# A change to a kernel

A Trainium2 kernel in raw Bass. Each change is traced through the code before it is run; then its result is given, and at the end why.

## The inputs

From the reference program:

~~~python
kernel_name = 'mk_vit_tower_postln_d1_tok_img256_r4_6442ec'
~~~

The reference program's inputs, by name, type and shape:

~~~text
x: float32 [32, 1, 224, 224]
L0_tok_W: float32 [64, 49]
L0_tok_b: float32 [64]
L0_tok_pos: float32 [1, 1024, 64]
L0_attn_Wq: float32 [64, 64]
L0_attn_bq: float32 [64]
L0_attn_Wk: float32 [64, 64]
L0_attn_bk: float32 [64]
L0_attn_Wv: float32 [64, 64]
L0_attn_bv: float32 [64]
L0_attn_Wo: float32 [64, 64]
L0_attn_bo: float32 [64]
L0_ffn_gate_w: float32 [64, 8]
L0_ffn_gate_b: float32 [8]
L0_ffn_w1: float32 [8, 64, 256]
L0_ffn_b1: float32 [8, 256]
L0_ffn_w2: float32 [8, 256, 64]
L0_ffn_b2: float32 [8, 64]
~~~

## The kernel

This version passes the check below. Parts that the changes do not touch are left out, as marked.

~~~python
from contextlib import ExitStack
import numpy as np
import concourse.bass as bass
from concourse import mybir
F32 = mybir.dt.float32
F32R = mybir.dt.float32r
BF16 = mybir.dt.bfloat16
U32 = mybir.dt.uint32
ALU = mybir.AluOpType
ACT = mybir.ActivationFunctionType
AX = mybir.AxisListType
NB = 32
S = 1024
D = 64
PATCH = 49
P = 128
NT = S // P
T = NB * S
E = 8
FF = 256
CAP = -(-5 * T // (4 * E))
EPS = 1e-5
FAR = float(1 << 20)
FMAX = 3.4028235e38
ROW = D + 2
KTOK = D + 1 + PATCH
KA = D + 1
CG = D + E
GH = CG + 2
GP = D - 1 + GH
GT = CG + 1
HALF = 512
HB = FF // P
W1C = FF + 1
W2C = HB * D + HB
UNIT = 256
UT = UNIT // P
PAIRS = 2
CT = PAIRS * UT
REGION = T + UNIT
DUMMY = E * REGION
SLOTS = DUMMY + UNIT
BIG = float(1 << 19)
PACK = 1 << 19
NC = (NB * S // UNIT + E) // 4
HOST = [*range(6, NB + 1)]
INSIDE = len(HOST)
def image_of(c):
    if c < INSIDE:
        return (HOST[c] - 3) // 2 * 2
    for n in (NB - 4, NB - 2):
        if c < n - 1:
            return n
    return NB - 1
IMAGE = [image_of(c) for c in range(NC)]
TABLES = sorted(set(IMAGE))
TAKEN = [4 * IMAGE.count(n) for n in TABLES]
STARTS = [sum(TAKEN[:i]) for i in range(len(TABLES))]
UNITS = sum(TAKEN)
LEFT = max(TAKEN)
LAST = IMAGE.index(NB - 1)
NBUF = 3
NOUT = 4
WIDE = (P, P, 1, E, E, NT, E, E * E, LEFT, E, E + 1)
DEEP = (KTOK, D, D, D, E, 1, KA)
def build(nc, x, posT, wqk, wide, deep, w1, w2, out):
    slots = nc.dram_tensor("slots", (SLOTS, ROW), F32, kind="Internal").ap()
    with ExitStack() as ctx:
        def sb(name, shape, dt=F32):
            return ctx.enter_context(nc.sbuf_tensor(name, shape, dt))
        def ps(name, shape):
            return ctx.enter_context(nc.psum_tensor(name, shape, F32))
        def sem(name):
            return ctx.enter_context(nc.semaphore(name))
        def views(tile, widths):
            at, parts = 0, []
            for w in widths:
                parts.append(tile[:, at:at + w])
                at += w
            return parts
# ... lines 81 to 185 left out
        b_rs = sb("b_rs", [P, NT])
        b_o = sb("b_o", [P, NOUT, NT, D])
        b_ix = sb("b_ix", [P, NOUT, NT], U32)
        p_misc = ps("p_misc", [P, 2, HALF])
        p_sm = ps("p_sm", [P, 2, HALF])
        p_st = ps("p_st", [P, 2, HALF])
        p_u = ps("p_u", [P, 2, HALF])
        def flat(t):
            return t[:, :, :].rearrange("p a b -> p (a b)")
        def tiles(t, w):
            return t[:, :, 0:4 * w].rearrange("p a (t c) -> p a t c", c=w)
        def four(ap):
            return ap.rearrange("p (a t) c -> p a t c", a=2)
        def per_token(ap, n):
            return ap.unsqueeze(2).broadcast_to([P, NT, n])
        def per_column_e(ap, n):
            return ap.unsqueeze(1).broadcast_to([P, n, E])
        def per_column(ap, n):
            return ap.unsqueeze(1).broadcast_to([P, NT, n])
        def unit_rows(at):
            return slots[bass.ds(at, UNIT), :].rearrange("(p j) w -> p j w", j=UT)
        out_rows = out.rearrange("b s d -> (b s) d")
        turned = tiles(p_misc, GT)
        p_pos = p_sm[:, 1, 0:NT * E].rearrange("p (j e) -> p j e", e=E)
        p_cnt = p_sm[:, 1, NT * E:NT * E + E]
        def banks(c):
            if c < INSIDE:
                return p_misc[:, 0, :], (p_misc, p_misc), p_misc[:, 0, :]
            return p_st[:, 0, :], (p_misc, p_u), p_sm[:, 0, :]
        def back_place(c):
            return p_misc[:, 1, :] if c < INSIDE and HOST[c] < NB else p_st[:, 1, :]
        def turned_back(c):
            return back_place(c).rearrange("p (j u d) -> p u j d", j=CT, d=D)
        w_loaded = sem("w_loaded")
        x_loaded = [sem(f"x_loaded{i}") for i in range(2)]
        spread_qk = [sem(f"spread_qk{i}") for i in range(3)]
        spread_r = [sem(f"spread_r{i}") for i in range(2)]
        free_stored = sem("free_stored")
        table_step = sem("table_step")
        table_ready = sem("table_ready")
        scattered = [sem(f"scattered{i}") for i in range(2)]
        const_set = sem("const_set")
        pool_set = sem("pool_set")
        setup_v = sem("setup_v")
        setup_p = sem("setup_p")
        raw_loaded = sem("raw_loaded")
        xh_ready = sem("xh_ready")
        xl_ready = sem("xl_ready")
        qk_done = sem("qk_done")
        hi_ready = sem("hi_ready")
        lo_ready = sem("lo_ready")
        v_done = sem("v_done")
        v_ready = sem("v_ready")
        sm_done = sem("sm_done")
        max_done = sem("max_done")
        mt_done = sem("mt_done")
        shift_ready = sem("shift_ready")
        st_done = sem("st_done")
        exp_done = sem("exp_done")
        pv_done = sem("pv_done")
        u_ready = sem("u_ready")
        turn_done = sem("turn_done")
        tail_v = sem("tail_v")
        t_ready = sem("t_ready")
        tail_g = sem("tail_g")
        uc_ready = sem("uc_ready")
        sq_ready = sem("sq_ready")
        vs_ready = sem("vs_ready")
        rstd_ready = sem("rstd_ready")
        gap_ready = sem("gap_ready")
        ex_ready = sem("ex_ready")
        oh_ready = sem("oh_ready")
        pos_done = sem("pos_done")
        pos_read = sem("pos_read")
        prob_ready = sem("prob_ready")
        c_loaded = [sem(f"c_loaded{i}") for i in range(NBUF)]
        b_x_ready = sem("b_x_ready")
        b_t_done = sem("b_t_done")
        b_xT_ready = sem("b_xT_ready")
        b_h_done = sem("b_h_done")
        b_relu = sem("b_relu")
        b_y_done = sem("b_y_done")
        b_yT_ready = sem("b_yT_ready")
        b_back_done = sem("b_back_done")
        b_p_ready = sem("b_p_ready")
        b_clip_ready = sem("b_clip_ready")
        b_n_ready = sem("b_n_ready")
        b_num_ready = sem("b_num_ready")
        b_u_ready = sem("b_u_ready")
        b_mu_ready = sem("b_mu_ready")
        b_mm_ready = sem("b_mm_ready")
        b_c_ready = sem("b_c_ready")
        b_sq_ready = sem("b_sq_ready")
        b_vs_ready = sem("b_vs_ready")
        b_sd_ready = sem("b_sd_ready")
        b_rs_ready = sem("b_rs_ready")
        b_o_ready = sem("b_o_ready")
        b_scattered = [sem(f"b_scattered{i}") for i in range(NOUT)]
        set_link = sem("set_link")
        pool_step = sem("pool_step")
        POOL_SET = 2
        GS = 13
        NW = 5
        def of_parity(n, p, per):
            return (per // 2) * n + per - (per // 2) * p
        def run_windows(step, rounds):
            for b in range(-2, NB + 2):
                step(b, b % 6, lambda k: (b + k) // 3, lambda k: 0 <= b + k < NB)
            order = [chunk_of(NB - 1), chunk_of(NB), *range(INSIDE, LAST), None, None, *range(LAST, NC), None, None]
            rounds(zip(order[2:], order[1:], order))
        def chunk_of(b):
            return HOST.index(b) if b in HOST else None
        def max_place(n, j):
            return p_st if isinstance(n, int) and n == 0 and j % 2 else p_sm
        def after(eng, s, value):
            if not isinstance(value, int) or value > 0:
                eng.wait_ge(s, value)
        def wait_apart(eng, s, value):
            if not isinstance(value, int):
                value = eng.lower_val(value)
                eng.wait_ge(w_loaded, 16 * NW)
            if not isinstance(value, int) or value > 0:
                eng.wait_ge(s, value)
        block = ctx.enter_context(nc.Block())
        @block.sync
        def _(sp):
            for dst, src in ((c_deep[:, :], deep), (w_qk[:, :], wqk), (c_wide[:, :], wide),
                             (xt[0:D, 0, :], posT), (xt[0:D, 1, :], posT)):
                sp.dma_start(dst, src).then_inc(w_loaded, 16)
            for p in range(2):
                sp.dma_start(xt[KA:KTOK, p, :], x[p, :, :]).then_inc(x_loaded[p], 16)
            sp.dma_start(xr[KA:KTOK, :], x[1, :, :]).then_inc(raw_loaded, 16)
            def store_free_rows():
                sp.wait_ge(pool_set, POOL_SET)
                for e in range(E + 1):
                    sp.dma_start(unit_rows(e * REGION), free[:, :, :]).then_inc(free_stored, 16)
            def load_patches(n, p):
                sp.wait_ge(v_done, 2 * n - 2)
                sp.wait_ge(w_loaded, 16 * NW)
                sp.dma_start(xt[KA:KTOK, p, :], x[n, :, :]).then_inc(x_loaded[p], 16)
            def load_chunk(c):
                r = c % NBUF
                sp.wait_ge(table_ready, TABLES.index(IMAGE[c]) + 1)
                at, e = [], []
                for u in range(2 * PAIRS):
                    named = sp.value_load(tab[0:1, 2 * PAIRS * c + u:2 * PAIRS * c + u + 1], min_val=0,
                                          max_val=PACK * (E - 1) + DUMMY)
                    at.append((named & (PACK - 1)).with_bounds(min_val=0, max_val=DUMMY))
                    e.append((named >> 19).with_bounds(min_val=0, max_val=E - 1))
                if c == 0:
                    sp.wait_ge(free_stored, 16 * (E + 1))
                for p in range(2):
                    sp.wait_ge(scattered[p], 16 * NT * ((IMAGE[c] + 2 - p) // 2))
                if c >= NBUF:
                    sp.wait_ge(b_u_ready, c - NBUF + 1)
                    sp.wait_ge(b_yT_ready, c - NBUF + 1)
                for k in range(2 * PAIRS):
                    v, u = k // 2, k % 2
                    t = slice(v * UT, (v + 1) * UT)
                    sp.dma_start(b_in[:, r, u, t, :], unit_rows(at[k])).then_inc(c_loaded[r], 16)
                    sp.dma_start(b_w1[u * D:(u + 1) * D, r, v, :],
                                 w1[bass.ds(e[k], 1), :, :].rearrange("a k f -> (a k) f")).then_inc(c_loaded[r], 16)
                    sp.dma_start(b_w2[:, r, v, u, :], w2[bass.ds(e[k], 1), :, :].rearrange("a k f -> (a k) f"))\
                        .then_inc(c_loaded[r], 16)
            def step(b, c, third, has):
                par, tri = c % 2, (c + 2) % 3
                if b == 2:
                    store_free_rows()
                if has(2):
                    made, used = sp.lower_val(b + 3), sp.lower_val(NT * b)
                    sp.wait_ge(hi_ready, made)
                    sp.wait_ge(lo_ready, made)
                    if has(-1):
                        sp.wait_ge(st_done, used)
                    for dst, src in ((mQ[tri][0:D, :], hi[par][0:D, :]), (mQ[tri][D:P, :], hi[par][0:D, :]),
                                     (sK[tri][0:D, :], hi[par][D:P, :]), (sK[tri][D:P, :], lo[par][D:P, :])):
                        sp.dma_start(dst.bitcast(F32), src.bitcast(F32)).then_inc(spread_qk[tri], 16)
                if has(4):
                    sp.wait_ge(xl_ready, b + 4)
                    sp.wait_ge(w_loaded, 16 * NW)
                    sp.dma_start(xr[KA:KTOK, :], x[b + 4, :, :]).then_inc(raw_loaded, 16)
                if chunk_of(b + 1) is not None:
                    load_chunk(chunk_of(b + 1))
                if has(3) and has(0):
                    load_patches(b + 3, 1 - par)
                if has(2):
                    if has(0):
                        sp.wait_ge(st_done, NT * b + NT)
                    for dst, src in ((mR[par][0:D, :], lo[par][0:D, :]), (sR[par][0:D, :], hi[par][D:P, :])):
                        sp.dma_start(dst.bitcast(F32), src.bitcast(F32)).then_inc(spread_r[par], 16)
                if has(3) and has(1) and not has(0):
                    load_patches(b + 3, 1 - par)
            def rounds(alone):
                for c in range(INSIDE, NC):
                    load_chunk(c)
            run_windows(step, rounds)
            for r in range(NOUT):
                sp.wait_ge(b_scattered[r], 16 * NT * len(range(r, NC, NOUT)))
        @block.tensor
        def _(pe):
            pe.wait_ge(w_loaded, 16 * NW)
            pe.wait_ge(setup_v, 1)
            pe.matmul(p_misc[0:D, 0, 0:D], w_v[:, :], w_oTp[:, :], start=True, stop=True)
            pe.matmul(p_misc[0:D, 1, 0:E], c_centre[:, :], w_g[:, :], start=True, stop=True)
            pe.matmul(p_sm[0:D, 0, 0:1], w_oTp[:, :], w_bv[:, :], start=True, stop=True)\
                .then_inc(setup_p, 1)
            pe.wait_ge(setup_v, 2)
            pe.matmul(p_st[0:KA, 0, 0:CG], w_bl[:, :], w_cg[:, :], start=True, stop=True)
            pe.matmul(p_st[:, 1, 0:CG], w_lj[:, :], w_cg[:, :], start=True, stop=True)\
                .then_inc(setup_p, 1)
            pe.matmul(p_u[0:KTOK, 0, 0:2 * D], w_e[:, :], w_qk[:, :], start=True, stop=True)
            pe.wait_ge(setup_v, 3)
            pe.matmul(p_u[0:KTOK, 1, 0:GP], w_e[:, :], w_all[:, :], start=True, stop=True)\
                .then_inc(setup_p, 1)
            pe.wait_ge(setup_v, 4)
            def qk_product(n, p):
                pe.wait_ge(xl_ready, n + 1)
                if isinstance(n, int) and n == 1:
                    pe.wait_ge(lo_ready, 1)
                after(pe, v_ready, 2 * n - 2)
                if chunk_of(n - 3) is not None:
                    pe.wait_ge(b_yT_ready, chunk_of(n - 3) + 1)
                for w, part in ((w_qkh, xh), (w_qkh, xl), (w_qkl, xh)):
                    for a in range(2):
                        last = pe.matmul(p_misc[:, a, :], w[:, :], part[0:KTOK, a * HALF:(a + 1) * HALF],
                                         start=(w is w_qkh and part is xh), stop=(w is w_qkl))
                last.then_inc(qk_done, 1)
            def project(n, p, r, qk_next):
                if r == 0:
                    pe.wait_ge(x_loaded[p], of_parity(n, p, 16))
                    if qk_next:
                        pe.wait_ge(lo_ready, n + 2)
                    after(pe, t_ready, n - 1)
                    if chunk_of(n - 1) is not None:
                        pe.wait_ge(b_xT_ready, chunk_of(n - 1) + 1)
                    if chunk_of(n - 2) is not None:
                        pe.wait_ge(b_p_ready, chunk_of(n - 2) + 1)
                else:
                    pe.wait_ge(v_ready, 2 * n + 1)
                    if chunk_of(n - 1) is not None:
                        pe.wait_ge(b_relu, HB * (chunk_of(n - 1) + 1))
                for j in range(4):
                    t = 4 * r + j
                    last = pe.matmul(p_misc[:, j // 2, (j % 2) * GP:(j % 2 + 1) * GP],
                                     xt[0:KTOK, p, t * P:(t + 1) * P], w_px[:, :], start=True, stop=True)
                last.then_inc(v_done, 1)
            def max_scores(n, t, nth, j):
                if j == 0:
                    pe.wait_ge(spread_qk[t], 64 * nth + 64)
                    after(pe, shift_ready, n)
                    after(pe, pos_read, n - 2)
                after(pe, max_done, j - 1 if isinstance(n, int) and n == 0 else NT * n + j)
                for a, keys in ((0, sK[t]), (1, hi[n % 2])):
                    h = slice(a * D, (a + 1) * D)
                    last = pe.matmul(max_place(n, j)[:, a, :], mQ[t][h, j * P:(j + 1) * P],
                                     keys[h, a * HALF:(a + 1) * HALF], start=True, stop=True)
                last.then_inc(sm_done, 1)
            def max_turn(n, p):
                wait_apart(pe, max_done, NT * n + NT)
                pe.transpose(p_sm[0:NT, 0, 0:P], mx[:, p, :], c_id[:, :]).then_inc(mt_done, 1)
            def scores(n, p, t, k):
                if k == 0:
                    pe.wait_ge(spread_r[p], of_parity(n, p, 32))
                    pe.wait_ge(shift_ready, n + 1)
                after(pe, exp_done, NT * n + k)
                for a in range(2):
                    pe.matmul(p_st[:, a, :], sK[t][:, k * P:(k + 1) * P],
                              mQ[t][:, a * HALF:(a + 1) * HALF], start=True, stop=False)
                for a in range(2):
                    last = pe.matmul(p_st[:, a, :], sR[p][0:D + NT, k * P:(k + 1) * P],
                                     mR[p][0:D + NT, a * HALF:(a + 1) * HALF], start=False, stop=True)
                last.then_inc(st_done, 1)
            def weighted_sum(n, p, r, halves=(0, 1)):
                if r == 0:
                    pe.wait_ge(v_ready, 2 * n + 2)
                    after(pe, u_ready, n)
                pe.wait_ge(exp_done, NT * n + 2 * r + 2)
                for a in halves:
                    for k in (2 * r, 2 * r + 1):
# ... lines 465 to 470 left out
            def turn_sums(n, qk_next):
                pe.wait_ge(u_ready, n + 1)
                if qk_next:
                    pe.wait_ge(lo_ready, n + 4)
                else:
                    after(pe, v_ready, 2 * min(n + 2, NB))
                    if chunk_of(n) is not None:
                        pe.wait_ge(b_yT_ready, chunk_of(n) + 1)
                for j in range(NT):
                    last = pe.matmul(p_misc[:, j // 4, (j % 4) * GT:(j % 4 + 1) * GT],
                                     uu[:, j * P:(j + 1) * P], w_j[:, :], start=True, stop=True)
                last.then_inc(turn_done, 1)
            def rows_turn(c):
# ... lines 484 to 486 left out
                if c < INSIDE:
                    pe.wait_ge(t_ready, min(HOST[c], NB))
                elif c == INSIDE:
                    pe.wait_ge(exp_done, NT * NB)
                else:
                    pe.wait_ge(b_xT_ready, c)
                for j in range(CT):
                    last = pe.transpose(banks(c)[0][:, j * P:(j + 1) * P], b_x[:, j, :], c_id[:, :])
                last.then_inc(b_t_done, 1)
            def turn_back(c):
                place = back_place(c)
                pe.wait_ge(b_yT_ready, c + 1)
                if c >= 1:
                    pe.wait_ge(b_p_ready, c)
                for j in range(CT):
                    last = pe.transpose(place[:, j * P:(j + 1) * P], b_yT[:, j // UT, j % UT * P:(j % UT + 1) * P], c_id[:, :])
                last.then_inc(b_back_done, 1)
            def up(c, f):
                r, place = c % NBUF, banks(c)[1][f]
                if f == 0:
                    pe.wait_ge(b_xT_ready, c + 1)
                    if c < INSIDE:
                        pe.wait_ge(v_ready, min(2 * (HOST[c] + 1) + 1, 2 * NB))
                        after(pe, b_p_ready, c)
                    elif c == INSIDE:
                        pe.wait_ge(t_ready, NB)
                if c < INSIDE and f == 1:
# ... lines 514 to 524 left out
            def down(c):
                r, place = c % NBUF, banks(c)[2]
                pe.wait_ge(b_relu, HB * (c + 1))
                if c < INSIDE:
                    pe.wait_ge(v_ready, min(2 * (HOST[c] + 1) + 2, 2 * NB))
                elif c == INSIDE:
                    pe.wait_ge(shift_ready, NB)
                if c >= 1:
# ... lines 533 to 540 left out
            def positions(n):
                pe.wait_ge(oh_ready, n + 1)
                after(pe, tail_g, GS * n)
                pe.wait_ge(max_done, NT * min(n + 3, NB) if isinstance(n, int) else NT * n + 3 * NT)
                if n in TABLES:
                    pe.matmul(p_cnt, ones16[:, :], acc[:, :], start=True, stop=False)
                    pe.matmul(p_cnt, ones16[:, :], ohs[:, :], start=False, stop=True)
                pe.matmul(p_pos, ones16[:, :], per_column(acc[:, :], E), start=True, stop=False)
                for j in range(NT):
                    pe.matmul(p_pos[:, j:NT, :], id16[:, :],
                              oh[:, j, :].unsqueeze(1).broadcast_to([P, NT - j, E]),
                              start=False, stop=False, skip_group_check=j > 0)
                pe.matmul(p_pos, strict16[:, :], per_column(ohs[:, :], E), start=False, stop=True)\
                    .then_inc(pos_done, 1)
            def step(b, c, third, has):
                par = c % 2
                q = 1 - par
                if has(0):
                    max_turn(b, par)
                if has(-2):
                    positions(b - 2)
                if has(2):
                    qk_product(b + 2, par)
                for k in range(NT):
                    if has(0):
                        scores(b, par, c % 3, k)
                    if has(-1):
                        if k == 0:
                            weighted_sum(b - 1, q, 3)
                        if k == 1:
                            turn_sums(b - 1, has(2))
                    if k == 2 and has(0):
                        weighted_sum(b, par, 0, (0,))
                    m, back = chunk_of(b), chunk_of(b - 1)
                    if m is not None and k == 2:
                        rows_turn(m)
                    if back is not None and b <= NB and k == 2:
                        pe.wait_ge(t_ready, min(b, NB))
                        turn_back(back)
                    if m is not None and k in (4, 5):
                        up(m, k - 4)
                    if m is not None and k == 7:
                        down(m)
                    if has(1):
                        max_scores(b + 1, (c + 1) % 3, third(1), k)
                        if k in (3, 6):
                            project(b + 1, q, k // 6, has(2))
                    if has(0):
                        if k == 2:
                            weighted_sum(b, par, 0, (1,))
                        if k in (4, 5):
                            weighted_sum(b, par, 1, (k - 4,))
                        if k == 7:
                            weighted_sum(b, par, 2)
            def rounds(alone):
                for c, back, _ in alone:
                    if c is not None:
                        rows_turn(c)
                    if back is not None:
                        if back == INSIDE - 1:
                            pe.wait_ge(exp_done, NT * NB)
                        turn_back(back)
                    if c is not None:
                        up(c, 0)
                        up(c, 1)
                        down(c)
            run_windows(step, rounds)
        @block.scalar
        def _(act):
# ... lines 610 to 614 left out
            def qk_high(n, p, t, nth):
                act.wait_ge(qk_done, n + 1)
                if not isinstance(n, int) or n >= 2:
                    act.wait_ge(spread_qk[t], 64 * nth + 64)
                    act.wait_ge(spread_r[p], of_parity(n - 2, p, 32))
                    act.wait_ge(sm_done, NT * n - NT)
                act.activation(hi[p][:, :], flat(p_misc), ACT.Copy).then_inc(hi_ready, 1)
            def split_high(n):
                act.wait_ge(raw_loaded, 16 * n)
                act.wait_ge(qk_done, n)
                act.activation(xh[D:KTOK, :], xr[D:KTOK, :], ACT.Copy).then_inc(xh_ready, 1)
# ... lines 626 to 636 left out
            def exponent(n, k):
                act.wait_ge(st_done, NT * n + k + 1)
                after(act, pv_done, 4 * n + k // 2 - 1)
                act.activation(pT[k % 4][:, :], flat(p_st), ACT.Exp).then_inc(exp_done, 1)
            def u_copy(n):
                act.wait_ge(pv_done, 4 * n + 4)
                after(act, turn_done, n)
                act.activation(uu[:, :], flat(p_u), ACT.Copy).then_inc(u_ready, 1)
            def square(n):
                act.wait_ge(uc_ready, n + 1)
                after(act, vs_ready, n)
                act.activation(sq[:, :, :], uc[:, :, 0:D], ACT.Square).then_inc(sq_ready, 1)
            def gate_exp(n):
                act.wait_ge(gap_ready, n + 1)
                after(act, prob_ready, n)
                act.activation(ex[:, :, :], ld[:, :, :], ACT.Exp).then_inc(ex_ready, 1)
            def rows_beside(c):
                r = c % NBUF
                act.wait_ge(c_loaded[r], 96 * PAIRS * (c // NBUF + 1))
                if c >= 1:
                    act.wait_ge(b_t_done, c)
                act.activation(b_x[:, :, :].rearrange("p j (u d) -> p u j d", d=D), b_in[:, r, :, :, 0:D], ACT.Copy)\
                    .then_inc(b_x_ready, 1)
            def xT_copy(c):
                act.wait_ge(b_t_done, c + 1)
                if c >= 1:
                    act.wait_ge(b_h_done, HB * c)
                act.activation(b_xT[:, :, :].rearrange("p v r -> p (v r)"), banks(c)[0], ACT.Copy)\
                    .then_inc(b_xT_ready, 1)
# ... lines 666 to 675 left out
            def sums_copy(c):
                r = c % NBUF
                act.wait_ge(b_y_done, c + 1)
                if c >= 1:
                    act.wait_ge(b_back_done, c)
                act.activation(b_yT[:, 0, :], banks(c)[2][:, 0:UNIT], ACT.Identity, bias=b_w1[:, r, 0, FF:W1C])
                act.activation(b_yT[:, 1, :], banks(c)[2][:, UNIT:2 * UNIT], ACT.Identity,
                               bias=b_w1[:, r, 1, FF:W1C]).then_inc(b_yT_ready, 1)
            def squares(c):
                act.wait_ge(b_c_ready, c + 1)
                if c >= 1:
                    act.wait_ge(b_vs_ready, c)
                act.activation(b_sq[:, :, :], b_c[:, :, :], ACT.Square).then_inc(b_sq_ready, 1)
            def deviation(c):
                act.wait_ge(b_vs_ready, c + 1)
                if c >= 1:
                    act.wait_ge(b_rs_ready, c)
                act.activation(b_sd[:, :], b_vs[:, :], ACT.Sqrt, bias=b_eps[:, 0:1], scale=1.0 / D)\
                    .then_inc(b_sd_ready, 1)
            def step(b, c, third, has):
                par = c % 2
                q = 1 - par
                m, back, done = chunk_of(b), chunk_of(b - 1), chunk_of(b - 2)
                if has(2):
                    qk_high(b + 2, par, c % 3, third(0))
                if m is not None:
                    rows_beside(m)
                for k in range(NT):
                    if k == 1 and has(-1):
                        u_copy(b - 1)
                    if k == 1 and has(3):
                        split_high(b + 3)
                    if done is not None and b <= NB and k == 2:
                        deviation(done)
                    if has(0):
                        exponent(b, k)
                    if m is not None and k == 2:
                        xT_copy(m)
                    if m is not None and k in (4, 5):
                        rectify(m, k - 4)
                    if k == 3 and has(-1):
                        square(b - 1)
                    if k == 7 and has(-1):
                        gate_exp(b - 1)
                    if k in (3, 6) and has(1):
                        v_copy(b + 1, q, k // 6)
                if m is not None:
                    sums_copy(m)
                if back is not None and b <= NB:
                    squares(back)
            def rounds(alone):
                for c, back, done in alone:
                    if done is not None:
                        deviation(done)
                    if c is not None:
                        rows_beside(c)
                        xT_copy(c)
                        rectify(c, 0)
                        rectify(c, 1)
                        sums_copy(c)
                    if back is not None:
                        squares(back)
            run_windows(step, rounds)
        @block.vector
        def _(dve):
            links = [1]
            def link(ins):
                links[0] += 1
                ins.then_inc(set_link, 1)
                dve.wait_ge(set_link, links[0])
# ... lines 746 to 790 left out
            def split_low(n):
                dve.wait_ge(xh_ready, n + 1)
                dve.wait_ge(qk_done, n)
                dve.tensor_tensor(xl[D:KTOK, :], xr[D:KTOK, :], xh[D:KTOK, :].bitcast(F32), ALU.subtract)\
                    .then_inc(xl_ready, 1)
            def qk_low(n, p, t, nth):
                dve.wait_ge(hi_ready, n + 1)
                if not isinstance(n, int) or n >= 2:
                    dve.wait_ge(spread_qk[t], 64 * nth + 64)
                    dve.wait_ge(spread_r[p], of_parity(n - 2, p, 32))
                dve.tensor_tensor(lo[p][:, :], flat(p_misc), hi[p][:, :].bitcast(F32), ALU.subtract)\
                    .then_inc(lo_ready, 1)
            def row_max(n, p, j):
                dve.wait_ge(sm_done, NT * n + j + 1)
                if j == 0:
                    after(dve, mt_done, n - 1)
                dve.tensor_reduce(mx[:, p, j:j + 1], flat(max_place(n, j)), AX.X, ALU.max).then_inc(max_done, 1)
            def shift(n, p):
                dve.wait_ge(mt_done, n + 1)
                after(dve, st_done, NT * n - NT)
                dve.tensor_tensor(
                    mR[p][D:D + NT, :].rearrange("p (b c) -> p b c", c=P),
                    p_sm[0:NT, 0, 0:P].unsqueeze(1).broadcast_to([NT, NT, P]),
                    c_neg[:, :].unsqueeze(2).broadcast_to([NT, NT, P]), ALU.mult).then_inc(shift_ready, 1)
            TS = 3
            def attend(n, p):
                def step(i, ins):
                    ins.then_inc(tail_v, 1)
                    dve.wait_ge(tail_v, TS * n + i)
# ... lines 820 to 829 left out
            def sum_squares(n):
                dve.wait_ge(sq_ready, n + 1)
                after(dve, rstd_ready, n)
                dve.tensor_reduce(vs[:, :], sq[:, :, :], AX.X, ALU.add).then_inc(vs_ready, 1)
            def gate_step(n, i, ins):
                ins.then_inc(tail_g, 1)
                dve.wait_ge(tail_g, GS * n + i)
            def gate_logits(n):
                dve.wait_ge(rstd_ready, n + 1)
                gate_step(n, 1, dve.tensor_tensor(lg[:, :, :], uc[:, :, D:CG],
                                                  per_token(rstd[:, :], E), ALU.mult))
                gate_step(n, 2, dve.tensor_tensor(lb[:, :, :], lg[:, :, :],
                                                  per_column(c_gb[:, :], E), ALU.add))
                gate_step(n, 3, dve.tensor_reduce(lm[:, :], lb[:, :, :], AX.X, ALU.max))
            def gate_gaps(n):
                after(dve, ex_ready, n)
                dve.tensor_tensor(ld[:, :, :], lb[:, :, :], per_token(lm[:, :], E), ALU.subtract)\
                    .then_inc(gap_ready, 1)
                dve.wait_ge(gap_ready, n + 1)
                gate_step(n, 4, dve.scalar_tensor_tensor(
                    out=pri[:, :, :], in0=ld[:, :, :], scalar=0.0, in1=per_column(c_desc[:, :], E),
                    op0=ALU.is_equal, op1=ALU.mult))
                gate_step(n, 5, dve.tensor_reduce(pm[:, :], pri[:, :, :], AX.X, ALU.max))
            def gate_choice(n):
                gate_step(n, 6, dve.tensor_tensor(oh[:, :, :], pri[:, :, :], per_token(pm[:, :], E),
                                                  ALU.is_equal))
                with nc.allow_low_precision("counts up to 8"):
                    dve.tensor_reduce(ohs[:, :], oh[:, :, :].rearrange("p j e -> p e j"), AX.X, ALU.add)\
                        .then_inc(oh_ready, 1)
            def probability(n, p):
                dve.wait_ge(ex_ready, n + 1)
                gate_step(n, 7, dve.tensor_reduce(se[:, :], ex[:, :, :], AX.X, ALU.add))
                dve.reciprocal(pr[:, :], se[:, :])
            steps = [0]
            def table(ins):
                steps[0] += 1
                ins.then_inc(table_step, 1)
                dve.wait_ge(table_step, steps[0])
            def count_rows():
                table(dve.tensor_tensor(t_cnt[:, :], p_cnt, c_base[:, :], ALU.add))
            def full_units(n):
                last = n == TABLES[-1]
                if last:
                    table(dve.tensor_scalar(t_up[:, :], t_cnt[:, :], float(UNIT - 1), None, ALU.add))
                ends = t_up if last else t_cnt
                table(dve.tensor_scalar(t_f[:, :], ends[:, :], -UNIT, None, ALU.bitwise_and))
                table(dve.tensor_tensor(t_av[:, :], t_f[:, :], c_next[:, 0:E], ALU.subtract))
                if last:
                    table(dve.tensor_tensor(t_s[:, 0:E], t_cnt[:, :], t_av[:, :], ALU.subtract))
                table(dve.tensor_tensor(t_cum[:, :, :], per_column_e(t_av[:, :], E),
                                        c_tri[:, :].rearrange("p (a b) -> p a b", b=E), ALU.mult))
                table(dve.tensor_reduce(t_c[:, :], t_cum[:, :, :], AX.X, ALU.add))
            def unit_experts(n):
                k = TAKEN[TABLES.index(n)]
                table(dve.tensor_tensor(t_ge[:, 0:k, :], c_unit[:, 0:k].unsqueeze(2).broadcast_to([P, k, E]),
                                        per_column_e(t_c[:, :], k), ALU.is_ge))
                table(dve.tensor_reduce(t_e[:, 0:k], t_ge[:, 0:k, :], AX.X, ALU.add))
                table(dve.tensor_scalar(t_ex[:, 0:k], t_e[:, 0:k], float(E - 1), None, ALU.min))
            def unit_places(n):
                i = TABLES.index(n)
                k, at = TAKEN[i], STARTS[i]
                begin, end = (t_s, t_cnt) if n == TABLES[-1] else (c_next, t_f)
                table(dve.tensor_tensor(t_da[:, :], begin[:, 1:E + 1], end[:, :], ALU.subtract))
                table(dve.tensor_tensor(t_rd[:, 0:k, :], t_ge[:, 0:k, :], per_column_e(t_da[:, :], k), ALU.mult))
                table(dve.tensor_reduce(t_r[:, 0:k], t_rd[:, 0:k, :], AX.X, ALU.add))
                table(dve.scalar_tensor_tensor(out=t_rb[:, 0:k], in0=t_r[:, 0:k], scalar=begin[:, 0:1],
                                               in1=c_unit[:, 0:k], op0=ALU.add, op1=ALU.add))
                table(dve.tensor_scalar(t_rc[:, 0:k], t_rb[:, 0:k], float(DUMMY), None, ALU.min))
                dve.scalar_tensor_tensor(out=tab[:, at:at + k], in0=t_ex[:, 0:k], scalar=float(PACK),
                                         in1=t_rc[:, 0:k], op0=ALU.mult, op1=ALU.add).then_inc(table_ready, 1)
            def take_units(n):
                rows_taken = float(UNIT * TAKEN[TABLES.index(n)])
                table(dve.tensor_tensor(t_l[:, :], t_c[:, :], t_av[:, :], ALU.subtract))
                table(dve.tensor_scalar(t_m[:, :], t_c[:, :], rows_taken, None, ALU.min))
                table(dve.scalar_tensor_tensor(out=t_x[:, :], in0=t_l[:, :], scalar=rows_taken, in1=t_m[:, :],
                                               op0=ALU.min, op1=ALU.subtract))
                table(dve.tensor_tensor(c_next[:, 0:E], c_next[:, 0:E], t_x[:, :], ALU.subtract))
            def slot_index(n, p):
                dve.wait_ge(pos_done, n + 1)
                if n in TABLES:
                    count_rows()
                gate_step(n, 8, dve.scalar_tensor_tensor(out=kp[:, :, :], in0=p_pos, scalar=float(CAP),
                                                         in1=oh[:, :, :], op0=ALU.is_le, op1=ALU.mult))
                dve.tensor_tensor(pa[:, :, :], p_pos, per_column(c_slot0[:, :], E), ALU.add)\
                    .then_inc(pos_read, 1)
                dve.wait_ge(pos_read, n + 1)
                gate_step(n, 9, dve.tensor_tensor(pc[:, :, :], pa[:, :, :], oh[:, :, :], ALU.mult))
                gate_step(n, 10, dve.tensor_reduce(si[:, :], pc[:, :, :], AX.X, ALU.add))
                gate_step(n, 11, dve.tensor_reduce(kept[:, :], kp[:, :, :], AX.X, ALU.add))
                after(dve, scattered[p], of_parity(n - 2, p, 16 * NT) if n >= 2 else 0)
                dve.tensor_tensor(rows[:, p, :, D], kept[:, :], pr[:, :], ALU.mult).then_inc(prob_ready, 1)
                gate_step(n, 12, dve.tensor_copy(idx[:, p, :], si[:, :]))
                with nc.allow_low_precision("counts up to 256"):
                    gate_step(n, 13, dve.tensor_tensor(acc[:, :], acc[:, :], ohs[:, :], ALU.add))
            def weigh(c):
                r = c % NBUF
                dve.wait_ge(b_back_done, c + 1)
                if c >= 1:
                    dve.wait_ge(b_num_ready, c)
                dve.tensor_tensor(b_p[:, :, :].rearrange("p (u j) d -> p u j d", u=2), turned_back(c),
                                  b_in[:, r, :, :, D].unsqueeze(3).broadcast_to([P, 2, CT, D]), ALU.mult)\
                    .then_inc(b_p_ready, 1)
            def finite(c):
                dve.wait_ge(b_p_ready, c + 1)
                dve.tensor_scalar(b_fin[:, :, :], b_p[:, :, :], 0.0, 0.0, ALU.mult, ALU.is_equal)
                dve.tensor_scalar(b_pos[:, :, :], b_p[:, :, :], 0.0, 1e4, ALU.max, ALU.min)
            def to_numbers(c):
                if c >= 1:
                    dve.wait_ge(b_u_ready, c)
                dve.tensor_scalar(b_neg[:, :, :], b_p[:, :, :], 0.0, -1e4, ALU.min, ALU.max)\
                    .then_inc(b_clip_ready, 1)
                dve.wait_ge(b_clip_ready, c + 1)
                dve.tensor_tensor(b_n[:, :, :], b_pos[:, :, :], b_neg[:, :, :], ALU.add).then_inc(b_n_ready, 1)
                dve.wait_ge(b_n_ready, c + 1)
                dve.copy_predicated(b_n[:, :, :], b_fin[:, :, :], b_p[:, :, :]).then_inc(b_num_ready, 1)
            def residual_sum(c):
                r, o = c % NBUF, c % NOUT
                dve.wait_ge(b_num_ready, c + 1)
                if c >= NOUT:
                    dve.wait_ge(b_scattered[o], 16 * NT * (c // NOUT))
                dve.tensor_copy(b_ix[:, o, :].rearrange("p (u j) -> p u j", u=2), b_in[:, r, :, :, D + 1])
                dve.tensor_tensor(b_u[:, :, :].rearrange("p (u j) d -> p u j d", u=2),
                                  b_n[:, :, :].rearrange("p (u j) d -> p u j d", u=2), b_in[:, r, :, :, 0:D], ALU.add)\
                    .then_inc(b_u_ready, 1)
                dve.wait_ge(b_u_ready, c + 1)
                dve.tensor_reduce(b_mu[:, :], b_u[:, :, :], AX.X, ALU.add).then_inc(b_mu_ready, 1)
            def centre(c):
                dve.wait_ge(b_mu_ready, c + 1)
                dve.tensor_scalar(b_mm[:, :], b_mu[:, :], 1.0 / D, None, ALU.mult).then_inc(b_mm_ready, 1)
                dve.wait_ge(b_mm_ready, c + 1)
                if c >= 1:
                    dve.wait_ge(b_o_ready, c)
                dve.tensor_tensor(b_c[:, :, :], b_u[:, :, :], per_token(b_mm[:, :], D), ALU.subtract)\
                    .then_inc(b_c_ready, 1)
            def sum_of_squares(c):
                dve.wait_ge(b_sq_ready, c + 1)
                if c >= 1:
                    dve.wait_ge(b_sd_ready, c)
                dve.tensor_reduce(b_vs[:, :], b_sq[:, :, :], AX.X, ALU.add).then_inc(b_vs_ready, 1)
            def scaled(c):
                dve.wait_ge(b_sd_ready, c + 1)
                dve.reciprocal(b_rs[:, :], b_sd[:, :]).then_inc(b_rs_ready, 1)
                dve.wait_ge(b_rs_ready, c + 1)
                dve.tensor_tensor(b_o[:, c % NOUT, :, :], b_c[:, :, :], per_token(b_rs[:, :], D), ALU.mult)\
                    .then_inc(b_o_ready, 1)
            def step(b, c, third, has):
                par = c % 2
                q = 1 - par
                m, back, done = [chunk_of(b - i) if b <= NB else None for i in range(3)]
                inside = m is not None or back is not None
                if has(0):
                    shift(b, par)
                if has(-2):
                    probability(b - 2, par)
                    slot_index(b - 2, par)
                if has(2):
                    qk_low(b + 2, par, c % 3, third(0))
                for j in range(NT):
                    if j == 1 and inside and has(-1):
                        attend(b - 1, q)
                    if back is not None and j == 2:
                        weigh(back)
                    if has(1):
                        row_max(b + 1, q, j)
                    if j == 1 and not inside and has(-1):
                        attend(b - 1, q)
                    if b - 2 in TABLES[:-1]:
                        if j == 1:
                            full_units(b - 2)
                        if j == 2:
                            unit_experts(b - 2)
                        if j == 3:
                            unit_places(b - 2)
                        if j == 4:
                            take_units(b - 2)
                    if j == 0 and has(3):
                        split_low(b + 3)
                    if has(-1):
                        if j == 3:
                            sum_squares(b - 1)
                        if j == 5:
                            gate_logits(b - 1)
                        if j == 6:
                            gate_gaps(b - 1)
                        if j == 7:
                            gate_choice(b - 1)
                    if done is not None:
                        if j == 0:
                            sum_of_squares(done)
                        if j == 2:
                            scaled(done)
                    if back is not None:
                        if j == 3:
                            finite(back)
                        if j == 4:
                            to_numbers(back)
                        if j == 5:
                            residual_sum(back)
                        if j == 6:
                            centre(back)
                if b - 2 == TABLES[-1]:
                    full_units(b - 2)
                    unit_experts(b - 2)
                    unit_places(b - 2)
            def rounds(alone):
                for c, back, done in alone:
                    if done is not None:
                        sum_of_squares(done)
                    if back is not None:
                        weigh(back)
                        finite(back)
                    if done is not None:
                        scaled(done)
                    if back is not None:
                        to_numbers(back)
                        residual_sum(back)
                        centre(back)
            run_windows(step, rounds)
        @block.gpsimd
        def _(pool):
            pool.memset(free[:, :, :], 0.0).then_inc(pool_set, 1)
            pool.wait_ge(pool_set, 1)
            pool.memset(free[:, :, D + 1:ROW], FAR).then_inc(pool_set, 1)
            pool.wait_ge(w_loaded, 16 * NW)
            pool.wait_ge(const_set, 2)
            for p in range(2):
                pool.tensor_scalar(rows[:, p, :, D + 1], c_tok[:, :], float((p - 2) * S), None, ALU.add)\
                    .then_inc(pool_set, 1)
            pool.wait_ge(pool_set, 4)
            PS = 2
            def residual(n, p):
                wait_apart(pool, t_ready, n + 1)
                wait_apart(pool, v_ready, 2 * n + 2)
                wait_apart(pool, oh_ready, n)
                wait_apart(pool, sq_ready, n)
                pool.tensor_tensor(uc[:, :, :], tt[:, :, :], hh[:, p, :, 0:CG], ALU.add)\
                    .then_inc(uc_ready, 1)
            def counted(n, i, ins):
                ins.then_inc(pool_step, 1)
                wait_apart(pool, pool_step, PS * n + i)
            def norm_root(n):
                wait_apart(pool, vs_ready, n + 1)
                counted(n, 1, pool.tensor_scalar(ve[:, :], vs[:, :], 1.0 / D, EPS, ALU.mult, ALU.add))
                pool.tensor_tensor(rstd[:, :], ve[:, :], c_half[:, :], ALU.pow).then_inc(rstd_ready, 1)
            def norm_rows(n, p):
                pool.wait_ge(rstd_ready, n + 1)
                if n >= 2:
                    pool.wait_ge(scattered[p], of_parity(n - 2, p, 16 * NT))
                pool.tensor_tensor(rows[:, p, :, 0:D], uc[:, :, 0:D], per_token(rstd[:, :], D), ALU.mult)
                counted(n, 2, pool.tensor_scalar(rows[:, p, :, D + 1], rows[:, p, :, D + 1], float(2 * S), None,
                                                 ALU.add))
            def scatter(n, p, tiles):
                if 0 in tiles:
                    wait_apart(pool, prob_ready, n + 1)
                    wait_apart(pool, tail_g, GS * n + GS)
                    wait_apart(pool, pool_step, PS * n + 2)
                for j in tiles:
                    pool.indirect_dma_start(slots, bass.IndirectOffsetOnAxis(ap=idx[:, p, j:j + 1], axis=0),
                                            rows[:, p, j, :], None, bounds_check=SLOTS - 1,
                                            oob_is_err=False).then_inc(scattered[p], 16)
            def spread_out(c, tiles=range(NT)):
                o = c % NOUT
                pool.wait_ge(b_o_ready, c + 1)
                if c == LAST and 0 in tiles:
                    for i in range(NOUT):
                        pool.wait_ge(b_scattered[i], 16 * NT * len(range(i, LAST, NOUT)))
                for j in tiles:
                    pool.indirect_dma_start(out_rows, bass.IndirectOffsetOnAxis(ap=b_ix[:, o, j:j + 1], axis=0),
                                            b_o[:, o, j, :], None, bounds_check=T - 1,
                                            oob_is_err=False).then_inc(b_scattered[o], 16)
            def step(b, c, third, has):
                par = c % 2
                full = has(0)
                done = chunk_of(b - 2) if full else chunk_of(NB - 2) if b == NB + 1 else None
                if full and done is not None:
                    scatter(b - 2, par, range(4))
                    residual(b - 1, 1 - par)
                    scatter(b - 2, par, range(4, NT))
                    norm_root(b - 1)
                    spread_out(done, range(5))
                    norm_rows(b - 1, 1 - par)
                    spread_out(done, range(5, NT))
                    return
                if has(-2):
                    scatter(b - 2, par, range(6 if full else 4))
                if has(-1):
                    residual(b - 1, 1 - par)
                if has(-2):
                    scatter(b - 2, par, range(6, NT) if full else range(4, 6))
                if has(-1):
                    norm_root(b - 1)
                    norm_rows(b - 1, 1 - par)
                if has(-2) and not full:
                    scatter(b - 2, par, range(6, NT))
                if done is not None:
                    spread_out(done)
            def rounds(alone):
                for c, back, done in alone:
                    if done is not None:
                        spread_out(done)
            run_windows(step, rounds)
_INS = ["x", "posT", "wqk", "wide", "deep", "w1", "w2"]
def kernel(x, L0_tok_W, L0_tok_b, L0_tok_pos, L0_attn_Wq, L0_attn_bq, L0_attn_Wk, L0_attn_bk, L0_attn_Wv,
           L0_attn_bv, L0_attn_Wo, L0_attn_bo, L0_ffn_gate_w, L0_ffn_gate_b, L0_ffn_w1, L0_ffn_b1,
           L0_ffn_w2, L0_ffn_b2):
    import concourse.bacc as bacc
    from concourse.bass_utils import run_bass_kernel_spmd
    n = 32
    f = np.float32
    def columns(a):
        return a.reshape(*a.shape[:-1], P, NT).swapaxes(-1, -2).reshape(a.shape)
    patches = np.asarray(x).reshape(NB, n, 7, n, 7).transpose(0, 2, 4, 1, 3).reshape(NB, PATCH, S)
    wq, wk = np.asarray(L0_attn_Wq), np.asarray(L0_attn_Wk)
    up = np.concatenate([np.asarray(L0_ffn_w1), np.asarray(L0_ffn_b2)[:, :, None]], axis=2)
    down = np.asarray(L0_ffn_w2).reshape(E, HB, P, D).transpose(0, 2, 1, 3).reshape(E, P, HB * D)
    bias1 = np.asarray(L0_ffn_b1).reshape(E, HB, P).transpose(0, 2, 1)
    def all_rows(a):
        a = np.asarray(a, f).reshape(-1)
        return np.broadcast_to(a, (P, a.size))
    first = REGION * np.arange(E) + UNIT
    sumcol = np.zeros((P, 1), f)
    sumcol[[D - 1, P - 1]] = 1
    arrays = {
        "x": columns(patches),
        "posT": columns(np.asarray(L0_tok_pos)[0].T),
        "wqk": np.concatenate([np.concatenate([wq.T, wk.T], axis=1),
                               np.concatenate([np.asarray(L0_attn_bq), np.asarray(L0_attn_bk)])[None]]),
        "w1": up,
        "w2": np.concatenate([down, bias1], axis=2),
        "wide": np.concatenate([
            np.eye(P, dtype=f), np.triu(np.ones((P, P), f), 1), sumcol,
            np.broadcast_to(np.arange(E, 0, -1, dtype=f), (P, E)),
            all_rows(first - 1),
            np.arange(S, dtype=f).reshape(P, NT),
            np.broadcast_to(np.asarray(L0_ffn_gate_b), (P, E)),
            all_rows(np.tril(np.ones((E, E)))), all_rows(UNIT * np.arange(LEFT)),
            all_rows(first), all_rows([*first, BIG])], axis=1),
        "deep": np.concatenate([
            np.eye(D, dtype=f), np.asarray(L0_tok_b)[:, None], np.asarray(L0_tok_W),
            np.eye(D, dtype=f) - f(1 / D), np.asarray(L0_attn_Wv), np.asarray(L0_attn_Wo).T,
            np.asarray(L0_ffn_gate_w), np.asarray(L0_attn_bv)[:, None],
            np.eye(D, dtype=f), np.asarray(L0_attn_bo)[:, None]], axis=1),
    }
    nc = bacc.Bacc("TRN2", target_bir_lowering=False, num_devices=1)
    args, given = [], {}
    for name in _INS:
        a = np.ascontiguousarray(arrays[name])
        given[f"in_{name}"] = a
        args.append(nc.dram_tensor(f"in_{name}", a.shape, mybir.dt.from_np(a.dtype), kind="ExternalInput").ap())
    out = nc.dram_tensor("out_0", (NB, S, D), F32, kind="ExternalOutput").ap()
    build(nc, *args, out)
    r = run_bass_kernel_spmd(nc, [given], core_ids=[0])
    return r.results[0]["out_0"]
~~~

## The check

Each version is built for the chip and then run in the instruction-level simulator with its race detector on. The run must end, and the outputs must be finite and agree with the reference within bounds. A version can fail by a data race, a semaphore race, a deadlock, NaN or inf, wrong values, a read of memory that it has not written, or a refusal by the build. The simulator fills memory that was never written with NaN and refuses most reads of bytes that still belong to an earlier tile. The race detector takes semaphore waits and drains, with what follows from them, as order. Queue order serves between TensorE's matmuls and transposes, except in the row-tile case below; on another engine it does not order a compute instruction's write after an earlier compute instruction's read, whatever the distance. It also counts as data races, when nothing orders them, two engines on one PSUM bank and 32-partition quadrant, reads included; two matmuls from different row tiles of one tiling mode into one bank and quadrant; and two Pool instructions in which different Q7 cores both read or both write the same 16 partitions, the cores being counted from each operand's start partition. A wait on an engine's compute instruction covers its earlier compute instructions. Most reads of SBUF or PSUM bytes last written under another tensor's name are refused, padding included.

## Change 1, to the kernel above

~~~diff
--- before.py
+++ after.py
@@ -280,7 +280,7 @@
         b_sd_ready = sem("b_sd_ready")
         b_rs_ready = sem("b_rs_ready")
         b_o_ready = sem("b_o_ready")
-        b_scattered = [sem(f"b_scattered{i}") for i in range(NOUT)]
+        b_scattered = [[sem(f"b_scattered{i}{h}") for h in range(2)] for i in range(NOUT)]
         set_link = sem("set_link")
         pool_step = sem("pool_step")
         POOL_SET = 2
@@ -380,7 +380,8 @@
                     load_chunk(c)
             run_windows(step, rounds)
             for r in range(NOUT):
-                sp.wait_ge(b_scattered[r], 16 * NT * len(range(r, NC, NOUT)))
+                for h in range(2):
+                    sp.wait_ge(b_scattered[r][h], 8 * NT * len(range(r, NC, NOUT)))
         @block.tensor
         def _(pe):
             pe.wait_ge(w_loaded, 16 * NW)
@@ -946,7 +947,8 @@
                 r, o = c % NBUF, c % NOUT
                 dve.wait_ge(b_num_ready, c + 1)
                 if c >= NOUT:
-                    dve.wait_ge(b_scattered[o], 16 * NT * (c // NOUT))
+                    for h in range(2):
+                        dve.wait_ge(b_scattered[o][h], 8 * NT * (c // NOUT))
                 dve.tensor_copy(b_ix[:, o, :].rearrange("p (u j) -> p u j", u=2), b_in[:, r, :, :, D + 1])
                 dve.tensor_tensor(b_u[:, :, :].rearrange("p (u j) d -> p u j d", u=2),
                                   b_n[:, :, :].rearrange("p (u j) d -> p u j d", u=2), b_in[:, r, :, :, 0:D], ALU.add)\
@@ -1092,11 +1094,12 @@
                 pool.wait_ge(b_o_ready, c + 1)
                 if c == LAST and 0 in tiles:
                     for i in range(NOUT):
-                        pool.wait_ge(b_scattered[i], 16 * NT * len(range(i, LAST, NOUT)))
+                        for h in range(2):
+                            pool.wait_ge(b_scattered[i][h], 8 * NT * len(range(i, LAST, NOUT)))
                 for j in tiles:
                     pool.indirect_dma_start(out_rows, bass.IndirectOffsetOnAxis(ap=b_ix[:, o, j:j + 1], axis=0),
                                             b_o[:, o, j, :], None, bounds_check=T - 1,
-                                            oob_is_err=False).then_inc(b_scattered[o], 16)
+                                            oob_is_err=False).then_inc(b_scattered[o][2 * j // NT], 16)
             def step(b, c, third, has):
                 par = c % 2
                 full = has(0)
@@ -1126,7 +1129,9 @@
             def rounds(alone):
                 for c, back, done in alone:
                     if done is not None:
-                        spread_out(done)
+                        for h in range(2):
+                            pool.wait_ge(b_scattered[(done - 1) % NOUT][h], 8 * NT * ((done - 1) // NOUT + 1))
+                            spread_out(done, range(h * NT // 2, (h + 1) * NT // 2))
             run_windows(step, rounds)
 _INS = ["x", "posT", "wqk", "wide", "deep", "w1", "w2"]
 def kernel(x, L0_tok_W, L0_tok_b, L0_tok_pos, L0_attn_Wq, L0_attn_bq, L0_attn_Wk, L0_attn_bk, L0_attn_Wv,
~~~

### Trace

1. The diff, hunk by hunk.
 - Hunk 1: `b_scattered` becomes a list of NOUT = 4 pairs, named `b_scattered00` to `b_scattered31`, so eight semaphores replace four.
 - Hunk 2: the closing waits of the sync queue cover both halves of each slot, with factor 8 * NT in place of 16 * NT.
 - Hunk 3: `residual_sum` on VectorE waits on both halves before it rewrites `b_ix[:, o]`; `b_o[:, o]` is rewritten later.
 - Hunk 4: `spread_out` on Pool waits on both halves at `c == LAST`, and tile j increments `b_scattered[o][2 * j // NT]`.
 - Hunk 5: in `rounds`, Pool issues the tiles in two halves, each behind a new wait on the same half of chunk `done - 1`.
 - No buffer, bank, shape or operand changes.

2. Constants. NT = 8 and UNIT = 256, so NC = (32 * 1024 // 256 + 8) // 4 = 34. HOST is 6 to 32, so INSIDE = 27. `image_of` gives 30 for c = 27 and 28 (28 < 29), and 31 from c = 29 on, so LAST = 29. The new unit 8 * NT is 64.

3. Do the names and the semaphore count hold? `f"b_scattered{i}{h}"` with i in 0..3 and h in 0..1 gives eight distinct names. The other printed declarations come to fewer than a hundred, against the 256 on the core, of which some are reserved. Every printed use of `b_scattered` is changed: the SP end, `residual_sum`, the LAST wait, the increment and the new wait. None still treats an element as one semaphore.

4. Which half does each tile increment? The expression reads as (2 * j) // 8: j = 0, 1, 2, 3 give 0, and j = 4, 5, 6, 7 give 1 (2 * 4 = 8). Each chunk therefore adds 4 * 16 = 64 to each half of its slot. `spread_out(done, range(5))` followed by `range(5, NT)`, inside a step, crosses the half boundary, but the index depends on j alone, so the totals remain 64 and 64. DMA increments stay 16 each.

5. Does every chunk get scattered exactly once? In steps, `full` holds for b up to 31, where done = chunk_of(29) = 23. At b = 32, done is None. At b = 33 it is chunk_of(30) = 24, issued with the default `range(NT)`. In `rounds`, order = [25, 26, 27, 28, None, None, 29, 30, 31, 32, 33, None, None]. The triples from zip have done = 25, 26, 27, 28, None, None, 29, ..., 33. In the new code h = 0 gives range(0, 4) and h = 1 gives range(4, 8), since 1 * 8 // 2 = 4 and 2 * 8 // 2 = 8. All eight tiles are issued, none of them twice.

6. Are the closing waits on SP reachable and complete? For r = 0 the chunks are 0, 4, ..., 32, nine of them, so 576 on each half. For r = 1 they are 1, ..., 33, also nine. For r = 2 and 3 (last 30 and 31) there are eight, so 512. Each half has received exactly that by step 4. Both halves are waited on, so every output write has landed when SP ends.

7. Is the reuse of `b_o` and `b_ix` still guarded? `residual_sum(c)` for c >= 4 waits on both halves for 64 * (c // 4).
 - First trip c = 4: 64, which is chunk 0 alone.
 - Middle c = 17, slot 1: 64 * 4 = 256, which is chunks 1, 5, 9, 13.
 - Last c = 33: 64 * 8 = 512, chunks 1 to 29.

 The `for h in range(2)` loop covers both halves. `scaled(c)` writes `b_o` later in the VectorE stream than those waits, and `b_o_ready` follows it.

8. Can a different increment meet one of these waits? The Trainium skill's DMA page warns that with several DMAs on one semaphore, a later DMA's early completions can fill a partial count. Here every threshold is the whole sum issued so far on that half. The four DMAs of a half may finish in any order, yet 64k needs all of them. Chunk c + 4's tiles on the same slot wait at `pool.wait_ge(b_o_ready, c + 1)`, taken with its own c. That is reached only after VectorE passed the two waits of step 7, so no increment of the next round exists while the earlier count is incomplete.

9. The new waits in `rounds`, by hand.
 - done = 25: chunk 24, slot 0, value 64 * (24 // 4 + 1) = 448. Chunks 0, 4, ..., 24 are seven, and 7 * 64 = 448.
 - done = 28: chunk 27, slot 3, 64 * 7 = 448; chunks 3, ..., 27 are seven.
 - done = 29: chunk 28, slot 0, 64 * 8 = 512; eight chunks.
 - done = 33: chunk 32, slot 0, 576; nine chunks.

 Each value equals what has been issued up to that place, neither more nor less. Pool waits before issuing, and no later chunk of that slot precedes the wait in its queue.

10. Could Pool hang on a wait for its own DMAs? The DMAs of chunk done - 1 were issued earlier in the Pool stream (chunk 24 at b = 33, before any round). Their completion comes from the DMA engines and needs no further Pool instruction. The h = 1 wait sits between the halves of chunk `done` but names another slot, since (done - 1) % 4 differs from done % 4, so it never asks for tiles not yet issued.

11. Could the delay close a cycle through VectorE? In the triple (33, 32, 31), VectorE runs `residual_sum(32)`, which needs chunk 28's scatter. Pool issues that in the fourth triple, after `b_o_ready` reaches 29 from `scaled(28)`, which VectorE runs in that same fourth triple, earlier. For `residual_sum(33)` chunk 29 is needed: Pool issues it in the triple (31, 30, 29), after chunk 28 has completed and after `scaled(29)`, both earlier than `residual_sum(33)`. Every dependence points backward.

12. What of the LAST wait, now that the call is split? `spread_out(29, range(0, 4))` has 0 in tiles, so it waits on both halves of every slot: i = 0 gives chunks 0 to 28, eight, 512; i = 1, 2, 3 give seven, 448. All were issued before. The second call, range(4, 8), skips the block, but it stands behind the first in Pool's own stream, and the waits covered both halves. The order between earlier output rows and those of the last table is kept.

13. Do the halves weaken any order among output writes? Half h of chunk `done` now follows half h of chunk `done - 1`, where `rounds` previously put nothing between them. No removed wait lacks its pair: each old 128-count wait is replaced by two 64-count waits. Pool's `b_o_ready` wait is repeated at each half with the same value and is harmless. No operand or engine rule is newly involved.

14. Weighing. No count disagrees, no wait names an increment issued later in its own queue, and both halves guard every reuse. The riskiest access is the rewrite of `b_ix[:, o]` and `b_o[:, o]` while a scatter still reads them; `dve.wait_ge(b_scattered[o][h], 8 * NT * (c // NOUT))` over both h closes it. The left-out lines, among them parts of `attend`, `down` and `rectify`, are not guessed at. The forecast is that the version passes, with only some overlap lost on Pool at the end.

Verdict before the run: it passes the check (chance of passing: 96 in 100).

### Result

The version passed the check. It also gave the right result on a Trainium2 chip.

## Why change 1 passed

A near version failed with a semaphore race:

~~~text
SemaphoreRace: Pool (I-18985) waits for semaphore $171 b_scattered0 >= 832, which can be met by Pool (I-18962) (incremented it to 784), Pool (I-18965) (incremented it to 800), Pool (I-18968) (incremented it to 816), Pool (I-18971) (incremented it to 832) and also by Pool (I-18974) (incremented it to 848), Pool (I-18977) (incremented it to 864), Pool (I-18980) (incremented it to 880), Pool (I-18983) (incremented it to 896): on hardware the wait may pass after either.
~~~

From that version to this one (the hunks that bear on the fault; 2 others are left out):

~~~diff
--- before.py
+++ after.py
@@ -281,5 +281,5 @@
         b_rs_ready = sem("b_rs_ready")
         b_o_ready = sem("b_o_ready")
-        b_scattered = [sem(f"b_scattered{i}") for i in range(NOUT)]
+        b_scattered = [[sem(f"b_scattered{i}{h}") for h in range(2)] for i in range(NOUT)]
         set_link = sem("set_link")
         pool_step = sem("pool_step")
@@ -1088,6 +1090,4 @@
                                             rows[:, p, j, :], None, bounds_check=SLOTS - 1,
                                             oob_is_err=False).then_inc(scattered[p], 16)
-            def landed(c, n):
-                pool.wait_ge(b_scattered[c % NOUT], 16 * (NT * (c // NOUT) + n))
             def spread_out(c, tiles=range(NT)):
                 o = c % NOUT
@@ -1095,9 +1095,10 @@
                 if c == LAST and 0 in tiles:
                     for i in range(NOUT):
-                        pool.wait_ge(b_scattered[i], 16 * NT * len(range(i, LAST, NOUT)))
+                        for h in range(2):
+                            pool.wait_ge(b_scattered[i][h], 8 * NT * len(range(i, LAST, NOUT)))
                 for j in tiles:
                     pool.indirect_dma_start(out_rows, bass.IndirectOffsetOnAxis(ap=b_ix[:, o, j:j + 1], axis=0),
                                             b_o[:, o, j, :], None, bounds_check=T - 1,
-                                            oob_is_err=False).then_inc(b_scattered[o], 16)
+                                            oob_is_err=False).then_inc(b_scattered[o][2 * j // NT], 16)
             def step(b, c, third, has):
                 par = c % 2
@@ -1129,12 +1130,7 @@
                 for c, back, done in alone:
                     if done is not None:
-                        for j in range(0, NT, 2):
-                            if j > 4:
-                                landed(done, j - 4)
-                            elif j < 4:
-                                landed(done - 1, NT + j - 4)
-                            else:
-                                landed(done - 1, NT)
-                            spread_out(done, range(j, j + 2))
+                        for h in range(2):
+                            pool.wait_ge(b_scattered[(done - 1) % NOUT][h], 8 * NT * ((done - 1) // NOUT + 1))
+                            spread_out(done, range(h * NT // 2, (h + 1) * NT // 2))
             run_windows(step, rounds)
 _INS = ["x", "posT", "wqk", "wide", "deep", "w1", "w2"]
~~~

The change adds Pool waits on the scatters of the chunk just before. They hold because each threshold is the whole sum issued so far on its semaphore, so no later increment can stand in for a missing one.

The near version waited on part of a chunk. The numbers identify `landed(24, 4)`, called for `done` 25: 16 * (8 * 6 + 4) = 832. Six earlier chunks on slot 0 give 768, and the eight scatters of chunk 24 raise it from 768 to 896. The message names the first four (784 to 832) and also the last four (848 to 896): all eight had been issued, so any four completions could reach 832.

Here `.then_inc(b_scattered[o][2 * j // NT], 16)` sends tiles 0 to 3 and 4 to 7 to different semaphores. For `done` 25 the wait `8 * NT * ((done - 1) // NOUT + 1)` is 448 on each half: seven chunks times 64, everything issued there. Chunk 28, next on that slot, comes later in Pool's stream.

The deciding rule is in the message: a wait that different increments can meet is a race. The Trainium skill's DMA page agrees: DMAs sharing a semaphore can fill a partial count. The reported chip result is for this version; none is shown for the near version.

The trace in hindsight. The forecast was right. Step 8 decided it: later completions can fill a partial count, but each threshold is the whole sum on its half. Steps 4 and 9 supply the numbers, which recount correctly: 64 per chunk and half, and 448, 448, 512 and 576 for `done` 25, 28, 29 and 33. Step 14 ranks the reuse of `b_ix` and `b_o` as the riskiest access, while the near version broke at the Pool wait that steps 8 and 9 cover. Its remark on lost overlap is a guess, with no timing shown. The run settles the doubt about a hang in steps 10 and 11. No closing step rested on left-out lines.

To carry over. When a change adds a wait on part of a batch of DMAs, check that every increment of that semaphore which the threshold does not count is ordered after the wait or after the increments it counts; a partial count on a shared semaphore does not prove a subset while others, unordered with it, may be in flight: give the subset its own semaphore, as here, or wait for the whole sum.
